# A change to a kernel

A Trainium2 kernel in raw Bass. Each change is traced through the code before it is run; then its result is given, and at the end why.

## The inputs

From the reference program:

~~~python
kernel_name = 'mk_adj_resnorm_d2_adj_r2_372e08'
_drawn_inputs = setup_inputs
def setup_inputs(seed: int=0):
    np.random.seed(seed)
    _w = jnp.asarray
    def _rec_inputs():
        import jax
        import jax.numpy as jnp
        _gk = jax.random.key(seed)
        x = -0.0004776 + 1.001 * jax.random.normal(jax.random.fold_in(_gk, 1), (1354, 512), jnp.float32)
        _a = jax.random.bernoulli(jax.random.fold_in(_gk, 2), 0.0118168, (1354, 1354))
        _a = jnp.logical_or(_a, jnp.eye(1354, dtype=bool))
        _af = _a.astype(jnp.float32)
        adj = _af
        return (x, adj)
    x, adj = _rec_inputs()
    def _L0_gnn_setup():
        import jax, jax.numpy as jnp
        import numpy as np
        N, H, E, HEADS = (1500, 512, 10000, 8)
        DK = H // HEADS
        key = jax.random.key(seed)
        k1, k2, k3, k4 = jax.random.split(key, 4)
        inst_feature = jax.random.normal(k1, (N, H), dtype=jnp.float32)
        rel_pair_index = jax.random.randint(k2, (E, 2), 0, N, dtype=jnp.int64)
        agg = jnp.zeros((N, N), dtype=jnp.float32)
        agg = agg.at[rel_pair_index[:, 0], rel_pair_index[:, 1]].set(1.0)
        agg = agg.at[jnp.arange(N), jnp.arange(N)].set(1.0)
        std = float(np.sqrt(2.0 / (H + DK)))
        Wq = jax.random.normal(k3, (H, H), dtype=jnp.float32) * std
        Wk = jax.random.normal(k4, (H, H), dtype=jnp.float32) * std
        bq = jnp.zeros((H,), dtype=jnp.float32)
        bk = jnp.zeros((H,), dtype=jnp.float32)
        return {'inst_feature': inst_feature, 'aggregator_matrix': agg, 'rel_pair_index': rel_pair_index, 'Wq': Wq, 'bq': bq, 'Wk': Wk, 'bk': bk}
    _L0_gnn_all = _L0_gnn_setup()
    _L0_gnn_in = {k: v for k, v in _L0_gnn_all.items() if k in ('rel_pair_index', 'Wq', 'bq', 'Wk', 'bk')}
    del _L0_gnn_all
    def _L1_gnn_setup():
        import jax, jax.numpy as jnp
        import numpy as np
        N = 4096
        D = 512
        def adjacent_mat(adj):
            adj = adj + jnp.eye(adj.shape[0], dtype=adj.dtype)
            deg = jnp.sum(adj, axis=1)
            dinv = jnp.where(deg > 0, deg ** (-0.5), 0.0).astype(adj.dtype)
            return dinv[:, None] * adj * dinv[None, :]
        key = jax.random.key(seed)
        k1, k2 = jax.random.split(key)
        x = jax.random.normal(k1, (N, D), dtype=jnp.float32)
        Coefficient2 = 1e-08 * jnp.ones((N, N), dtype=jnp.float32)
        A = jax.random.uniform(k2, (N, N), dtype=jnp.float32)
        return {'x': x, 'Coefficient2': Coefficient2, 'A': A}
    _L1_gnn_all = _L1_gnn_setup()
    _L1_gnn_in = {k: v for k, v in _L1_gnn_all.items() if k in ()}
    del _L1_gnn_all
    return {'x': x, 'adj': adj, 'L0_gnn_rel_pair_index': _L0_gnn_in['rel_pair_index'], 'L0_gnn_Wq': _L0_gnn_in['Wq'], 'L0_gnn_bq': _L0_gnn_in['bq'], 'L0_gnn_Wk': _L0_gnn_in['Wk'], 'L0_gnn_bk': _L0_gnn_in['bk']}
def setup_inputs(seed=0):
    import zlib
    import numpy as np
    out = dict(_drawn_inputs(seed))
    spreads = {'L0_gnn_bq': (0.0, 0.8), 'L0_gnn_bk': (0.0, 0.8)}
    factors = {'L0_gnn_Wq': 4.81, 'L0_gnn_Wk': 4.595}
    for name, (base, spread) in spreads.items():
        noise = np.random.default_rng([zlib.crc32(name.encode()), seed]).standard_normal(out[name].shape)
        drawn = base * np.exp(spread * noise) if base else spread * noise
        out[name] = jnp.asarray(drawn.astype(out[name].dtype))
    for name, factor in factors.items():
        out[name] = (out[name] * factor).astype(out[name].dtype)
    return out
~~~

## The kernel

This version passes the check below. Parts that the changes do not touch are left out, as marked.

~~~python
import concourse.bass as bass
from concourse import mybir
from concourse.alu_op_type import AluOpType as ALU
from contextlib import ExitStack, contextmanager
import numpy as np
ACT = mybir.ActivationFunctionType
AX = mybir.AxisListType
f32, bf16, f16, i32 = mybir.dt.float32, mybir.dt.bfloat16, mybir.dt.float16, mybir.dt.int32
P = 128
N, H = 1354, 512
HEADS = 8
DK = H // HEADS
E = 10000
C = -(-N // P)
NP = C * P
TAIL = N - (C - 1) * P
EC = -(-E // P)
EFULL = E // EC
EREST = E - EFULL * EC
HC = H // P
STAGES = 3
DIAG = 1e-7
EPS = 1e-5
E_ZERO = float(np.exp(-DIAG))
FAR = 1e30
XS, ZS = 2048.0, 64.0
EXPONENT = 0x7F800000
TOP = 127 + 14 + 127
GROUP_A = list(range(0, 6))
GROUP_B = list(range(6, C))
LEFT_B = [8, 9, 10, 6, 7]
X_LOADS = [(0, 4), (4, 7), (7, 9), (9, C)]
BLOCK = 16
ECP = -(-EC // BLOCK) * BLOCK
HU = H + 3
PARTS = [(0, 6), (6, 8), (8, C)]
TWO_WAY = [(0, 6), (6, C - 1), (C - 1, C)]
TAIL_ROWS = [(0, 64), (64, TAIL)]
STORED = 16 * (C - 1 + len(TAIL_ROWS))
AHEAD = list(range(0, 5))
KEPT = [(0, 64), (64, 72), (72, EC)]
PLACED = [(0, 16), (16, 32), (32, 48), (48, 64), (64, 72), (72, EC)]
ROWS_V = (3,)
STAGE_T = [("u", 0), ("u", 1), ("u", 2), ("u", 3), ("bm", 0), ("bm", 1), ("bm", 2), ("bm", 3), ("bm", 4), ("stage", 0), ("stage", 1)]
STAGE_R = [("stage", 2), ("work", 0), ("work", 1), ("work", 2), ("stage", 0), ("stage", 1), ("stage", 2), ("work", 0), ("work", 1), ("work", 2), ("stage", 0)]
ROWS_S = tuple(r for r in range(C) if r not in ROWS_V)
SUB, OBJ, USED, SUB1, KEY = range(5)
EX_S, EX_0, EX_D, EX_N = 1, 1 + HEADS, 1 + 2 * HEADS, 1 + 3 * HEADS
ONE, FIRST = range(2)
SHARE, W_SELF, CHANGE, C_OWN, ONCE = range(5)
NS = 300
class Steps:
    def __init__(self, eng, sem, base=0, by=1):
        self.eng, self.sem, self.base, self.by, self.n = eng, sem, base, by, 0
    def __call__(self, instruction):
        instruction.then_inc(self.sem, self.by)
        self.n += self.by
        self.eng.wait_ge(self.sem, self.base + self.n)
PACK_STEPS, SCORE_STEPS, ROW_STEPS, LOOP2_STEPS, SUM_STEPS, LOOP3_STEPS = 4, 3, 9, 7, 4, 14
LOOP4_STEPS, TOTAL_STEPS = 17, 2
def build(nc, x, adj, adj_t, pairs, wq_t, bq, wk_t, bk, out):
    ctx = ExitStack()
    with ctx:
        ctx.enter_context(nc.allow_non_contiguous_dma(reason="the adjacency's diagonal"))
        def sb(name, shape, dt):
            return ctx.enter_context(nc.sbuf_tensor(name, shape, dt))
        def sem(name):
            return ctx.enter_context(nc.semaphore(name))
        at = sb("at", [P, C, NP], f16)
        bm = sb("bm", [P, C, NP], f16)
        xs = sb("xs", [P, C, H], f32)
        u = sb("u", [P, C, HU], f32)
        terms = sb("terms", [P, 2, C, H], f16)
        work = sb("work", [P, ECP * P], f16)
        stage = sb("stage", [P, STAGES * NP], f32)
        gath_t = sb("gath_t", [P, 2, HC, P], f32)
        biases = sb("biases", [1, 2, H], f32)
        slot_cols = sb("slot_cols", [P, P, BLOCK], f16)
        rank16 = sb("rank16", [P, ECP], f16)
        def onehot(lo, hi):
            return work[:, lo * P:hi * P].rearrange("p (s c) -> p s c", s=P)
        words = work[:, :].bitcast(f32)
        prod = words[:, 0:H]
        k_sb = words[:, H:2 * H]
        own = words[:, 2 * H:3 * H]
# ... lines 86 to 95 left out
        def staged(place):
            home, slot = place
            if home == "bm":
                return bm[:, 2 * slot:2 * slot + 2, 0:N].bitcast(f32)
            step = NP if home == "stage" else N
            return homes[home][:, slot * step:slot * step + N].rearrange("p (w n) -> p w n", w=2)
        def node_rows(i):
            return [(0, P)] if i < C - 1 else TAIL_ROWS
        def halves(row):
            return row.rearrange("p (w n) -> p w n", w=2)
        def landed(i):
            return 16 * len(node_rows(i))
        def columns_in(eng, k):
            eng.wait_ge(col_in[k], landed(k))
        def rows_in(eng, r):
            eng.wait_ge(row_in[r], landed(r))
        w_sb = stage[:, 0:2 * HC * H].rearrange("p (w c n) -> p w c n", w=2, c=HC)
        z_staged = stage[:, 0:8 * H].bitcast(f16).rearrange("p (s k d) -> p s k d", s=2, k=8)
        def z_term(s, k):
            return z_staged[:, s, k, :] if k < 8 else terms[:, s, k, :]
        spare = xs[:, :, :].rearrange("p c d -> p (c d)")
        homes_of = [0]
        def home(n):
            homes_of[0] += n
            assert homes_of[0] <= C * H
            return spare[:, homes_of[0] - n:homes_of[0]]
# ... lines 122 to 132 left out
        slot_row = sb("slot_row", [P, P], f16)
        slot_id = sb("slot_id", [P, EC], f32)
        raw = sb("raw", [P, EC, 2], i32)
        pf = sb("pf", [P, EC, 2], f32)
        pg = sb("pg", [P, EC, 2], f32)
        ok = sb("ok", [P, EC], f32)
        ok2 = sb("ok2", [P, EC], f32)
        at_idx = sb("at_idx", [P, EC], i32)
        kept = sb("kept", [P, EC], f32)
        code = sb("code", [P, EC, 3], f16)
        rank = sb("rank", [P, EC], f32)
        onecol = sb("onecol", [P, EC], f32)
        total16 = sb("total16", [P, len(KEPT)], f16)
        before16 = sb("before16", [P, len(KEPT)], f16)
        base = sb("base", [P, len(KEPT) + 1], f32)
        count_i = sb("count_i", [P, 2], i32)
        tiles_i = sb("tiles_i", [P, 1], i32)
        slots = sb("slots", [P, EC, 5], f32)
        scores = sb("scores", [P, EC, 3 * HEADS], f32)
        exps = sb("exps", [P, EC, EX_N], f32)
        firsts = sb("firsts", [P, EC, 2], f32)
        coefs = sb("coefs", [P, EC, 5], f32)
        first_i = sb("first_i", [P, 2], i32)
        eighth = sb("eighth", [P, 1], f32)
# ... lines 157 to 172 left out
        n_once = sb("n_once", [P, 1], f32)
        left = sb("left", [P, 1], f32)
        pre = sb("pre", [P, HEADS], f32)
        gain = sb("gain", [P, HEADS], f32)
        lose = sb("lose", [P, HEADS], f32)
        zz = sb("zz", [P, HEADS], f32)
        junk = sb("junk", [P, 3, HEADS], f32)
        coef = sb("coef", [P, 5], f32)
        norm = sb("norm", [P, 6], f32)
        spot = sb("spot", [P, 3], f32)
        spot_i = sb("spot_i", [P, 1], i32)
        one_z = sb("one_z", [P, C], f32)
        ratio = sb("ratio", [P, C], f32)
        a_ii = sb("a_ii", [P, C], f32)
        row_a = sb("row_a", [P, C], f32)
        col_a = sb("col_a", [P, C], f32)
        squares = sb("squares", [P, 2, C], f32)
        roots = sb("roots", [P, 2, C], f32)
        inverse = sb("inverse", [P, 2, C], f32)
        dinv_x = sb("dinv_x", [P, C], f32)
        dinv_z = sb("dinv_z", [P, C], f32)
        peak = sb("peak", [P, 6], f32)
        peak_i = sb("peak_i", [P, 2], i32)
        two16 = sb("two16", [P, P], f16)
        scale = sb("scale", [P, 2], f32)
        stats = sb("stats", [P, C, 6], f32)
        mv = sb("mv", [P, C, 2], f32)
        std = sb("std", [P, C], f32)
        rstd = sb("rstd", [P, C], f32)
        nmr = sb("nmr", [P, C], f32)
        warm = sb("warm", [P, 1], f32)
        eps_c = sb("eps_c", [P, 1], f32)
        ps = ctx.enter_context(nc.psum_tensor("ps", [P, 8, 512], f32))
        u_rows = nc.dram_tensor("u_rows", [N, HU], f32).ap()
        x1_rows = nc.dram_tensor("x1_rows", [N + P, H], f32).ap()
        bm_rows = nc.dram_tensor("bm_rows", [N, NP], f16).ap()
        pads = sem("pads")
        pairs_in = sem("pairs_in")
        x_in = [sem("x_in0"), sem("x_in1"), sem("x_in2"), sem("x_in3")]
        bias_in = sem("bias_in")
        w_in = sem("w_in")
        col_in = [sem(f"col_in{k}") for k in range(C)]
        row_in = [sem(f"row_in{r}") for r in range(C)]
        at_even = sem("at_even")
        at_odd = sem("at_odd")
        consts = sem("consts")
        pool_step = sem("pool_step")
        pool_passed = sem("pool_passed")
        idx_ready = sem("idx_ready")
        kept_in = [sem(f"kept_in{b}") for b in range(len(KEPT))]
        peak_found = sem("peak_found")
        peak_row = sem("peak_row")
        scale_ready = sem("scale_ready")
        x_hi = sem("x_hi")
        x_lo = sem("x_lo")
        ax_done = sem("ax_done")
        ax_out = sem("ax_out")
        ax_read = sem("ax_read")
        pads_s = sem("pads_s")
        rows_s = sem("rows_s")
        rows_v = sem("rows_v")
        bm_ready = sem("bm_ready")
        deg_ready = sem("deg_ready")
        root_ready = sem("root_ready")
        v_step = sem("v_step")
        v_passed = sem("v_passed")
        total_in = sem("total_in")
        l1_ranked = sem("l1_ranked")
        base_done = sem("base_done")
        tiles_ready = sem("tiles_ready")
        counts_ready = sem("counts_ready")
        u_stored = sem("u_stored")
        bm_stored = sem("bm_stored")
        x1_stored = sem("x1_stored")
        l1_step = sem("l1_step")
        score_step = sem("score_step")
        l1_onehot = sem("l1_onehot")
        l1_packed = sem("l1_packed")
        first_idx = sem("first_idx")
        eighth_ready = sem("eighth_ready")
        l1_slots = sem("l1_slots")
        idx_taken = sem("idx_taken")
        l1_sub = sem("l1_sub")
        l1_obj = sem("l1_obj")
        t_sub = sem("t_sub")
        t_obj = sem("t_obj")
        l1_turned = sem("l1_turned")
        l1_turned_sb = sem("l1_turned_sb")
        l1_k = sem("l1_k")
        l1_q = sem("l1_q")
        l1_k_sb = sem("l1_k_sb")
        l1_tile = sem("l1_tile")
        l2_step = sem("l2_step")
        row_step = sem("row_step")
        id_copied = sem("id_copied")
        id_row = sem("id_row")
        id_read = sem("id_read")
        away_ready = sem("away_ready")
        once_ready = sem("once_ready")
# ... lines 272 to 334 left out
        x_rows = x[0:(C - 1) * P, :].rearrange("(c p) d -> p c d", p=P)
        adj_flat = adj_t.rearrange("a b -> (a b)").rearrange("(n o) -> n o", o=1)
        def ax_bank(i):
            return i if i < 8 else i - 8
        def bx_bank(i):
            return i % 5
        def rows_cast(eng, r):
            if r in ROWS_V:
                eng.wait_ge(rows_v, ROWS_V.index(r) + 1)
            else:
                eng.wait_ge(rows_s, ROWS_S.index(r) + 1)
        @contextmanager
        def later(eng, tiles, passed=None):
            with eng.Fori(0, tiles) as t:
                with eng.If(t > 0):
                    yield t
                    if passed is not None:
                        eng.sem_inc(passed, 1)
        def loop_tiles(eng):
            eng.wait_ge(tiles_ready, 1)
            return eng.value_load(tiles_i[0:1, 0:1], min_val=1, max_val=EC)
        block = ctx.enter_context(nc.Block())
        @block.sync
        def _(sp):
            sp.wait_ge(pads, 1)
            sp.dma_start(raw[0:EFULL, :, :], pairs[0:EFULL * EC, :].rearrange("(p c) two -> p c two", c=EC)).then_inc(pairs_in, 16)
            sp.dma_start(raw[EFULL:EFULL + 1, 0:EREST, :],
                         pairs[EFULL * EC:E, :].rearrange("(p c) two -> p c two", p=1)).then_inc(pairs_in, 16)
            sp.wait_ge(pads, 2)
            for (lo, hi), arrived in zip(X_LOADS, x_in):
                full = min(hi, C - 1)
                sp.dma_start(xs[:, lo:full, :], x_rows[:, lo:full, :]).then_inc(arrived, 16)
# ... lines 367 to 382 left out
            def bm_out(m):
                sp.wait_ge(bm_ready, m + 1)
                for i in range(*TWO_WAY[m]):
                    for a, b in node_rows(i):
                        sp.dma_start(bm_rows[i * P + a:i * P + b, :], bm[a:b, i, :]).then_inc(bm_stored, 16)
            bm_out(0)
            sp.wait_ge(rows_s, len(ROWS_S))
            sp.dma_start(w_sb[:, 0, :, :], wq_t.rearrange("(c p) n -> p c n", p=P)).then_inc(w_in, 16)
            sp.dma_start(w_sb[:, 1, :, :], wk_t.rearrange("(c p) n -> p c n", p=P)).then_inc(w_in, 16)
            for m, (lo, hi) in enumerate(PARTS):
                sp.wait_ge(counts_ready, m + 1)
                for i in range(lo, hi):
                    for a, b in node_rows(i):
                        sp.dma_start(u_rows[i * P + a:i * P + b, :], u[a:b, i, :]).then_inc(u_stored, 16)
                if m == 0:
                    bm_out(1)
                    bm_out(2)
                for i in range(lo, hi):
                    sp.wait_ge(x1_ready, i + 1)
                    for a, b in node_rows(i):
                        sp.dma_start(x1_rows[i * P + a:i * P + b, :], xs[a:b, i, :]).then_inc(x1_stored, 16)
            tiles = loop_tiles(sp)
            sp.wait_ge(x1_fixed, tiles * 16)
            sp.sem_inc(s_passed, 1)
            sp.wait_ge(xt_lo, C)
            for i in range(C):
                for a, b in node_rows(i):
                    sp.dma_start(xs[a:b, i, :], x1_rows[i * P + a:i * P + b, :]).then_inc(x1_in, 16)
            for i in range(C):
                sp.wait_ge(scaled, i + 1)
                for a, b in node_rows(i):
                    sp.dma_start(out[i * P + a:i * P + b, :], xs[a:b, i, :]).then_inc(out_done, 16)
            sp.wait_ge(out_done, STORED)
        @block.gpsimd
        def _(pool):
            step = Steps(pool, pool_step)
            for t in (ident, ident16, above16):
                v = 1.0 if t is above16 else 0.0
                pool.memset(t[:, :], v).then_inc(pool_step, 1)
                step.n += 1
            pool.wait_ge(pool_step, step.n)
            for t in (ident, ident16):
                pool.affine_select(out=t[:, :], in_=t[:, :], compare_op=ALU.not_equal, fill=1.0, base=0,
                                   pattern=[[-1, P]], channel_multiplier=1).then_inc(consts, 1)
            pool.affine_select(out=above16[:, :], in_=above16[:, :], compare_op=ALU.is_gt, fill=0.0, base=0,
                               pattern=[[1, P]], channel_multiplier=-1).then_inc(consts, 1)
            imp = dict(allow_small_or_imprecise_dtypes=True)
            pool.iota(slot_row[:, :], pattern=[[1, P]], base=1, channel_multiplier=0, **imp).then_inc(consts, 1)
            pool.iota(slot_id[:, :], pattern=[[P, EC]], base=0, channel_multiplier=1, **imp).then_inc(consts, 1)
            pool.iota(slot_col[:, :], pattern=[[1, P]], base=0, channel_multiplier=0, **imp).then_inc(consts, 1)
            pool.wait_ge(idx_ready, 1)
            for (lo, hi), landed_in in zip(KEPT, kept_in):
                for c in range(lo, hi):
                    pool.indirect_dma_start(out=kept[:, c:c + 1], out_offset=None, in_=adj_flat,
                                            in_offset=bass.IndirectOffsetOnAxis(ap=at_idx[:, c:c + 1], axis=0)).then_inc(landed_in, 16)
            pool.wait_ge(xt_lo, C)
            pool.wait_ge(x1_stored, STORED)
            def pool_wait(signal, value):
                pool.wait_ge(signal, value)
                pool.sem_inc(pool_passed, 1)
            def gather(dst, matrix, index, done):
                pool.indirect_dma_start(out=dst, out_offset=None, in_=matrix,
                                        in_offset=bass.IndirectOffsetOnAxis(ap=index, axis=0)).then_inc(done, 16)
            def take_indices(t, into, signal, n):
                pool.tensor_copy(into[:, :], slots[:, bass.ds(t, 1), 0:2].rearrange("p o f -> p (o f)")).then_inc(signal, 1)
                pool_wait(signal, n)
            def gather_rows(index):
                gather(own_u, u_rows, index[:, 0:1], l4_own)
                gather(row_x0, x1_rows[0:N, :], index[:, 0:1], l4_x0)
            pool_wait(u_stored, STORED)
            pool_wait(bm_stored, STORED)
            pool_wait(first_idx, 1)
            gather(x_obj, x, first_i[:, 1:2], t_obj)
            gather(x_own, x, first_i[:, 0:1], t_sub)
            gather_rows(first_i)
            tiles = loop_tiles(pool)
            pool_wait(l1_slots, tiles * 2)
            gather(bm_e, bm_rows, first_i[:, 0:1], l4_bm)
            with later(pool, tiles) as t:
                take_indices(t, so_i, idx_taken, t)
                gather(gath[:, 1, :], x, so_i[:, 1:2], l1_obj)
                gather(gath[:, 0, :], x, so_i[:, 0:1], l1_sub)
                pool_wait(l1_tile, t + 1)
            with later(pool, tiles) as t:
                pool_wait(l3_tile, t)
                take_indices(t, row_i, u_idx, t)
                gather(own_u, u_rows, row_i[:, 0:1], l3_u)
            pool_wait(l3_tile, tiles)
            def scatter(t):
                pool_wait(l4_x1, t + 1)
                pool.indirect_dma_start(out=x1_rows, out_offset=bass.IndirectOffsetOnAxis(ap=spot_i[:, 0:1], axis=0),
                                        in_=moved, in_offset=None).then_inc(x1_fixed, 16)
                pool_wait(x1_fixed, t * 16 + 16)
                pool.sem_inc(row_free, 1)
            def objects(turn, o):
                take_indices(o, so_i, obj_idx, turn)
                gather(gath[:, 1, :], x, so_i[:, 1:2], l4_obj)
                pool_wait(l4_sum, turn + 1)
            with later(pool, tiles) as o:
                objects(o, o)
            scatter(0)
            with later(pool, tiles) as t:
                pool_wait(l4_tile, t)
                take_indices(t, row_i, row_idx, t)
                gather_rows(row_i)
                gather(bm_e, bm_rows, row_i[:, 0:1], l4_bm)
                gather(x_own, x, row_i[:, 0:1], l4_sub)
                with pool.Fori(0, tiles) as o:
                    objects(t * tiles + o, o)
                scatter(t)
        @block.scalar
        def _(act):
# ... lines 495 to 510 left out
            def ax_evacuate(n, i):
                act.wait_ge(ax_done, n + 1)
                act.activation(u[:, i, 0:H], ps[:, ax_bank(i), :], ACT.Copy, scale=scale[:, 1:2]).then_inc(ax_out, 1)
            def adj_rows(r):
                rows = P if r < C - 1 else TAIL
                rows_in(act, r)
                if r == 0:
                    act.wait_ge(at_odd, 5)
                if r == C - 1:
                    act.wait_ge(pads, 8)
                act.activation(halves(bm[0:rows, r, 0:N]), staged(STAGE_R[r])[0:rows, :, :], ACT.Copy,
                               accum_out=row_a[0:rows, r:r + 1]).then_inc(rows_s, 1)
            def roots_of(m):
                lo, hi = PARTS[m]
                act.wait_ge(var0, m + 1)
                act.activation(roots[:, :, lo:hi], squares[:, :, lo:hi], ACT.Sqrt).then_inc(std0, 1)
            def norm_and_high(i):
                act.activation(xs[:, i, :], xs[:, i, :], ACT.Identity, scale=inverse[:, 0, i:i + 1],
                               bias=nmr[:, i:i + 1]).then_inc(x1_ready, 1)
                if i < C - 1:
                    act.wait_ge(ax_read, i + 1)
                else:
                    act.wait_ge(ax_done, C)
                act.wait_ge(x1_ready, i + 1)
                act.activation(terms[:, 0, i, :], xs[:, i, :], ACT.Copy, scale=dinv_x[:, i:i + 1]).then_inc(xt_hi, 1)
# ... lines 536 to 546 left out
            for i in GROUP_A:
                norm_and_high(i)
            for n, i in enumerate(LEFT_B):
                ax_evacuate(len(GROUP_A) + n, i)
            for m in (1, 2):
                roots_of(m)
# ... lines 553 to 555 left out
            def bx_evacuate(i):
                act.wait_ge(bx_done, i + 1)
                act.activation(u[:, i, 0:H], ps[:, bx_bank(i), :], ACT.Copy).then_inc(bx_out, 1)
# ... lines 559 to 563 left out
            def turned(t, factor):
                for w in (1, 0):
                    act.wait_ge(l1_turned, 2 * t + 2 - w)
                    act.activation(gath_t[:, w, :, :], ps[:, 7, :].rearrange("p (c s) -> p c s", c=HC), ACT.Copy).then_inc(l1_turned_sb, 1)
                act.wait_ge(l1_k, t + 1)
                act.activation(k_sb, ps[:, 6, :], ACT.Copy, scale=factor).then_inc(l1_k_sb, 1)
            def exponentials(t, e):
                act.wait_ge(l2_arg, t + 1)
                act.activation(e, e, ACT.Exp, scale=-1.0).then_inc(l2_exp, 1)
            def row_root(t):
                act.wait_ge(l4_var, t + 1)
                act.activation(norm[:, 2:3], norm[:, 1:2], ACT.Sqrt, bias=eps_c[:, 0:1]).then_inc(l4_root, 1)
# ... lines 576 to 601 left out
        def _(pe):
            def together_step(k, first, last, bank_free, ready, matrix, done, chunks=GROUP_A, bank_of=lambda i: i):
                ready(k)
                for i in chunks:
                    if first:
                        bank_free(i)
                    for s in range(2):
                        m = pe.matmul(ps[:, bank_of(i), :], matrix[:, k, i * P:(i + 1) * P], z_term(s, k),
                                      start=first and s == 0, stop=last and s == 1)
                    if last:
                        m.then_inc(done, 1)
                return m
            def in_turn(first, last, bank_free, bank_of, matrix, done):
                def one_chunk(i):
                    bank_free(i)
                    for k in range(C):
                        for s in range(2):
                            m = pe.matmul(ps[:, bass.ds(bank_of(i), 1), :].rearrange("p o d -> p (o d)"),
                                          matrix[:, k, bass.ts(i, P)], z_term(s, k),
                                          start=(k == 0 and s == 0), stop=(k == C - 1 and s == 1))
                    m.then_inc(done, 1)
# ... lines 623 to 630 left out
            def together(chunks, after, bank_of, bank_free, ready, matrix, done, read=None, between=None):
                def step(k, first, last):
                    ready(k)
                    for i in chunks if first else after:
                        if first:
                            bank_free(i)
                        for s in range(2):
                            m = pe.matmul(ps[:, bank_of(i), :], matrix[:, bass.ds(k, 1), i * P:(i + 1) * P].rearrange("p o n -> p (o n)"),
                                          terms[:, s, bass.ds(k, 1), :].rearrange("p o d -> p (o d)"),
                                          start=first and s == 0, stop=last and s == 1)
                        if last:
# ... lines 642 to 651 left out
            def bank_left(i):
                if i >= 8:
                    pe.wait_ge(ax_out, ax_bank(i) + 1)
            together(GROUP_B, LEFT_B, ax_bank, bank_left, lambda k: None, at, ax_done, ax_read)
            def bank_left_again(i):
                pe.wait_ge(ax_out, len(GROUP_A) if i >= 3 else len(GROUP_A) + 1 + i)
            def bx_chunk(i, lo=0, hi=C):
                if lo == 0:
                    pe.wait_ge(bx_out, i - 4)
                for k in range(lo, hi):
                    for s in range(2):
                        m = pe.matmul(ps[:, bx_bank(i), :], bm[:, k, i * P:(i + 1) * P], terms[:, s, k, :],
                                      start=(k == 0 and s == 0), stop=(k == C - 1 and s == 1))
                if hi == C:
                    m.then_inc(bx_done, 1)
            def ranks_of(b):
                pe.wait_ge(total_in, b + 1)
                if b:
                    pe.matmul(ps[:, 5, b:b + 1], ones16[:, :], before16[:, b:b + 1], start=True, stop=False)
                pe.matmul(ps[:, 5, b:b + 1], above16[:, :], total16[:, b:b + 1], start=(b == 0), stop=True).then_inc(base_done, 1)
            def pack(b, t=0):
                lo, hi = PLACED[b]
                pe.wait_ge(l1_onehot, t * len(PLACED) + b + 1)
                for c in range(lo, hi):
                    m = pe.matmul(ps[:, 7, 0:3], onehot(lo, hi)[:, :, c - lo], code[:, c, :], start=(c == 0), stop=(c == EC - 1))
                if hi == EC:
                    m.then_inc(l1_packed, 1)
            def first_ranks():
                pe.wait_ge(ax_out, C)
                ranks_of(0)
            pe.wait_ge(bm_ready, 3)
            together([3, 4, 0, 1, 2], AHEAD, lambda i: i, bank_left_again, lambda k: pe.wait_ge(xt_lo, k + 1), bm, bx_done,
                     between=first_ranks)
            last = len(KEPT) - 1
            bx_chunk(5)
            ranks_of(1)
# ... lines 688 to 696 left out
            def id_rows(sub1, key):
                pe.transpose(ps[:, 5, 0:P], sub1.to_broadcast([P, P]), ident[:, :])
                pe.transpose(ps[:, 5, P:2 * P], key.to_broadcast([P, P]), ident[:, :]).then_inc(id_row, 1)
            def bias_of(w):
                return pe.matmul(ps[:, 5 + w, :], ones[0:1, :], biases[0:1, w, :], start=True, stop=False)
            def turn_rows(w, rows):
                for c in range(HC):
                    m = pe.transpose(ps[:, 7, c * P:(c + 1) * P], rows[:, c * P:(c + 1) * P], ident[:, :])
                m.then_inc(l1_turned, 1)
            def project(w, lo, hi, done=None):
                for c in range(lo, hi):
                    m = pe.matmul(ps[:, 5 + w, :], gath_t[:, w, c, :], w_sb[:, w, c, :], start=False, stop=(c == HC - 1))
                if done is not None:
                    m.then_inc(done, 1)
# ... lines 711 to 713 left out
            with later(pe, tiles) as t:
                for b in range(len(PLACED)):
                    pack(b, t)
            pe.wait_ge(l1_slots, 2)
# ... lines 718 to 735 left out
            def away_rows():
                for g in range(2):
                    pe.matmul(ps[:, 6 + g, :], ident_b[:, :], away[:, :].rearrange("p (o s) -> p o s", o=1).to_broadcast([P, 4, P]),
                              start=True, stop=False)
            def score_rows(column):
                for h in range(HEADS):
                    m = pe.matmul(ps[:, 6 + h // 4, (h % 4) * P:(h % 4 + 1) * P], column(h).to_broadcast([P, P]), ident[:, :],
                                  is_transpose=True, start=False, stop=h % 4 == 3)
                    if h % 4 == 3:
                        m.then_inc(s_row, 1)
# ... lines 746 to 764 left out
            def row_turn(turn):
                pe.wait_ge(id_copied, turn)
                id_rows(other[:, 0:1], other[:, 1:2])
                pe.wait_ge(away_ready, turn + 1)
                away_rows()
                score_rows(lambda h: s_other[:, h:h + 1])
# ... lines 771 to 780 left out
            def sum_turn(turn, column, first):
                pe.transpose(ps[:, 7, 0:P], column.to_broadcast([P, P]), ident[:, :]).then_inc(l3_row, 1)
                pe.wait_ge(l3_same, turn)
                pe.matmul(ps[:, 5, 0:1 + HEADS], same[:, :], ex_other[:, :], start=first, stop=True, skip_group_check=True).then_inc(l3_sum, 1)
# ... lines 785 to 796 left out
            def total_turn(turn, column, first):
                pe.transpose(ps[:, 5, 0:P], column.to_broadcast([P, P]), ident[:, :]).then_inc(l4_row, 1)
                pe.wait_ge(l4_obj, turn * 16)
                pe.wait_ge(l4_same, turn + 1)
                pe.matmul(ps[:, 6, :], same[:, :], gath[:, 1, :], start=first, stop=True, skip_group_check=True).then_inc(l4_sum, 1)
# ... lines 802 to 804 left out
            def change_product(c, done, added, before):
                if c >= 2:
                    pe.wait_ge(added, before + c - 1)
                for s in range(2):
                    m = pe.matmul(ps[:, 6 + c % 2, :], bm_e[:, c * P:(c + 1) * P], dz[:, s, :], start=(s == 0), stop=(s == 1))
                m.then_inc(done, 1)
# ... lines 811 to 824 left out
            def bank_taken(i):
                if i == 0:
                    pe.wait_ge(last_chunk, 1)
                elif i < 5:
                    pe.wait_ge(bx_out, i + 6)
# ... lines 830 to 838 left out
        def _(dve):
# ... lines 840 to 849 left out
            main(dve.scalar_tensor_tensor(ok2[:, :], pf[:, :, 1], float(N), pf[:, :, 0], ALU.mult, ALU.add))
            dve.tensor_scalar(at_idx[:, :], ok2[:, :], 0.0, float(N * N - 1), ALU.max, ALU.min).then_inc(idx_ready, 1)
            dve.memset(bm[:, C - 1, :], 0.0).then_inc(pads, 1)
            dve.memset(row_a[:, C - 1:C], 0.0).then_inc(pads, 1)
# ... lines 854 to 872 left out
            def pieces(n):
                (lo, hi), arrived = X_LOADS[n], x_in[n]
                dve.wait_ge(arrived, 16 if hi < C else 16 + landed(C - 1))
                dve.tensor_reduce(peak[:, 1 + n:2 + n], xs[:, lo:hi, :].rearrange("p c d -> p (c d)"), AX.X, ALU.max,
                                  apply_absolute_value=True).then_inc(v_step, 1)
                main.n += 1
            pieces(0)
            main(dve.tensor_tensor(ok[:, :], pg[:, :, 0], pg[:, :, 1], ALU.mult))
            main(dve.tensor_tensor(ok2[:, :], pf[:, :, 0], pf[:, :, 1], ALU.not_equal))
            for n in range(1, len(X_LOADS)):
                pieces(n)
            dve.wait_ge(v_step, main.n)
            dve.tensor_reduce(peak[:, 0:1], peak[:, 1:1 + len(X_LOADS)], AX.X, ALU.max).then_inc(peak_found, 1)
            dve.wait_ge(peak_row, 1)
            main(dve.tensor_reduce(peak[:, 5:6], ps[:, 7, 0:P], AX.X, ALU.max))
# ... lines 888 to 911 left out
            def dense_finish(m):
                lo, hi = PARTS[m]
                dve.wait_ge(std0, m + 1)
                main(dve.reciprocal(inverse[:, :, lo:hi], roots[:, :, lo:hi]))
                dve.tensor_scalar(dinv_x[:, lo:hi], inverse[:, 1, lo:hi], XS, None, ALU.mult).then_inc(v_step, 1)
                dve.tensor_scalar(dinv_z[:, lo:hi], inverse[:, 1, lo:hi], 0.5 * ZS / XS, None, ALU.mult).then_inc(v_step, 1)
                dve.scalar_tensor_tensor(nmr[:, lo:hi], mv[:, lo:hi, 0], -1.0, inverse[:, 0, lo:hi], ALU.mult, ALU.mult).then_inc(v_step, 1)
                dve.tensor_scalar(u[:, lo:hi, H + 2], inverse[:, 1, lo:hi], XS, None, ALU.mult).then_inc(v_step, 1)
                main.n += 4
                dve.wait_ge(v_step, main.n)
                dve.sem_inc(nmr_ready, 1)
                dve.sem_inc(counts_ready, 1)
            def low_term(i):
                dve.wait_ge(xt_hi, i + 1)
                dve.scalar_tensor_tensor(terms[:, 1, i, :], xs[:, i, :], dinv_x[:, i:i + 1], terms[:, 0, i, :],
                                         ALU.mult, ALU.subtract).then_inc(xt_lo, 1)
            def two_way(first, last):
                for r in range(first, last):
                    if r in ROWS_V:
                        rows_in(dve, r)
                        dve.tensor_scalar(halves(bm[:, r, 0:N]), staged(STAGE_R[r]), 1.0, 0.0, ALU.mult, ALU.add,
                                          accum_out=row_a[:, r:r + 1]).then_inc(rows_v, 1)
                    rows_cast(dve, r)
                    dve.tensor_tensor(bm[:, r, :], bm[:, r, :], at[:, r, :], ALU.add).then_inc(v_step, 1)
                    main.n += 1
            def blocks(matrix, lo, hi):
                if hi - lo == 1:
                    return matrix[:, lo:hi, lo * P:hi * P]
                flat = matrix[:, :, :].rearrange("p c n -> p (c n)")
                return flat[:, lo * (NP + P):hi * (NP + P)].rearrange("p (c n) -> p c n", n=NP + P)[:, :, 0:P]
            def each(square, n):
                return square[:, :].rearrange("p (o s) -> p o s", o=1).to_broadcast([P, n, P])
            def add_identity(lo, hi):
                dve.wait_ge(v_step, main.n)
                dve.tensor_tensor(blocks(bm, lo, hi), blocks(bm, lo, hi), each(two16, hi - lo), ALU.add).then_inc(bm_ready, 1)
            def own_entries(lo, hi):
                own = gath_t[:, :, :, :].rearrange("p w c s -> p (w c s)").bitcast(f16)[:, 0:(hi - lo) * P].rearrange("p (c s) -> p c s", s=P)
                main(dve.tensor_tensor(own, blocks(at, lo, hi), each(ident16, hi - lo), ALU.mult))
                main(dve.tensor_reduce(a_ii[:, lo:hi], own, AX.X, ALU.add))
            def dense_rows(m):
# ... lines 952 to 954 left out
                main(dve.tensor_tensor(row_a[:, lo:hi], row_a[:, lo:hi], a_ii[:, lo:hi], ALU.subtract))
                dve.tensor_copy(u[:, lo:hi, H], row_a[:, lo:hi]).then_inc(v_step, 1)
                dve.tensor_copy(u[:, lo:hi, H + 1], a_ii[:, lo:hi]).then_inc(v_step, 1)
                dve.tensor_scalar(squares[:, 1, lo:hi], col_a[:, lo:hi], 0.5, 1.0, ALU.mult, ALU.add).then_inc(v_step, 1)
                main.n += 3
                main(dve.tensor_scalar(one_z[:, lo:hi], row_a[:, lo:hi], E_ZERO, 1.0, ALU.mult, ALU.add))
                main(dve.tensor_scalar(ratio[:, lo:hi], one_z[:, lo:hi], 1.0, 1.0 / E_ZERO, ALU.add, ALU.mult))
                main(dve.tensor_tensor(ratio[:, lo:hi], ratio[:, lo:hi], a_ii[:, lo:hi], ALU.subtract))
                dve.wait_ge(x_lo, C)
                for i in range(lo, hi):
                    dve.wait_ge(ax_out, i + 1 if i < len(GROUP_A) else len(GROUP_A) + 1 + LEFT_B.index(i))
                    dve.scalar_tensor_tensor(xs[:, i, :], xs[:, i, :], ratio[:, i:i + 1], u[:, i, 0:H], ALU.mult, ALU.add).then_inc(v_step, 1)
                main.n += hi - lo
                for i in range(lo, hi):
                    dve.wait_ge(v_step, main.n)
                    dve.bn_stats(stats[:, i, :], xs[:, i, :]).then_inc(v_step, 1)
                main.n += hi - lo
                for i in range(lo, hi):
                    dve.wait_ge(v_step, main.n)
                    dve.bn_aggr(mv[:, i, :], stats[:, i, :]).then_inc(v_step, 1)
                main.n += hi - lo
                main(dve.tensor_scalar(one_z[:, lo:hi], one_z[:, lo:hi], EPS ** 0.5 / E_ZERO, None, ALU.mult))
                main(dve.tensor_tensor(one_z[:, lo:hi], one_z[:, lo:hi], one_z[:, lo:hi], ALU.mult))
                dve.tensor_tensor(squares[:, 0, lo:hi], mv[:, lo:hi, 1], one_z[:, lo:hi], ALU.add).then_inc(var0, 1)
            def low_terms(first, last):
                for i in range(first, last):
                    low_term(i)
            dve.wait_ge(pads, 10)
            dve.wait_ge(pads_s, 3)
            dve.wait_ge(at_even, 6)
            dve.wait_ge(at_odd, 5)
            for lo, hi in TWO_WAY:
                own_entries(lo, hi)
            two_way(0, 6)
            add_identity(*TWO_WAY[0])
            dense_rows(0)
            dense_finish(0)
            two_way(6, C)
            add_identity(*TWO_WAY[1])
            add_identity(*TWO_WAY[2])
            low_terms(0, 6)
            dense_rows(1)
            dense_finish(1)
            dense_rows(2)
            low_terms(6, 8)
            dense_finish(2)
            low_terms(8, C)
            def totals(b):
                lo, hi = KEPT[b]
                dve.wait_ge(kept_in[b], 16 * (hi - lo))
                main(dve.scalar_tensor_tensor(ok[:, lo:hi], kept[:, lo:hi], 1.0, ok[:, lo:hi], ALU.is_equal, ALU.mult))
                main(dve.tensor_tensor_scan(rank[:, lo:hi], onecol[:, lo:hi], ok[:, lo:hi], 0.0, ALU.mult, ALU.add))
                dve.tensor_copy(total16[:, b:b + 1], rank[:, hi - 1:hi]).then_inc(total_in, 1)
                if b + 1 < len(KEPT):
                    dve.wait_ge(total_in, b + 1)
                    main(dve.tensor_tensor(before16[:, b + 1:b + 2], before16[:, b:b + 1], total16[:, b:b + 1], ALU.add))
            def ranked(b):
                lo, hi = KEPT[b]
                main(dve.scalar_tensor_tensor(rank[:, lo:hi], rank[:, lo:hi], base[:, b:b + 1], ok[:, lo:hi], ALU.add, ALU.mult))
                main(dve.tensor_copy(rank16[:, lo:hi], rank[:, lo:hi]))
            def place(b):
                lo, hi = PLACED[b]
                dve.tensor_tensor(onehot(lo, hi), rank16[:, lo:hi].rearrange("p (o c) -> p o c", o=1).to_broadcast([P, P, hi - lo]),
                                  slot_cols[:, :, 0:hi - lo], ALU.is_equal).then_inc(l1_onehot, 1)
            last = len(KEPT) - 1
            main(dve.memset(before16[:, 0:1], 0.0))
            totals(0)
            dve.wait_ge(base_done, 1)
            main(dve.tensor_copy(base[:, 0:1], ps[:, 5, 0:1]))
            ranked(0)
            for b in range(4):
                place(b)
            totals(1)
            dve.wait_ge(base_done, 2)
            main(dve.tensor_copy(base[:, 1:2], ps[:, 5, 1:2]))
            ranked(1)
            place(4)
            dve.memset(scores[:, :, HEADS:2 * HEADS], 0.0).then_inc(v_step, 1)
            dve.memset(scores[:, :, 2 * HEADS:3 * HEADS], DIAG).then_inc(v_step, 1)
            dve.memset(exps[:, 0, 0:1], 1.0).then_inc(v_step, 1)
            dve.memset(ex[:, 0:1], 1.0).then_inc(v_step, 1)
            main.n += 4
            totals(last)
            dve.wait_ge(base_done, last + 2)
            main(dve.tensor_copy(base[:, last:last + 2], ps[:, 5, last:last + 2]))
            ranked(last)
            place(5)
            main(dve.tensor_scalar(count_i[:, 0:1], base[:, last + 1:last + 2], 1.0, float(P - 1), ALU.max, ALU.add))
            dve.tensor_scalar(tiles_i[:, :], count_i[:, 0:1], 7, None, ALU.logical_shift_right).then_inc(tiles_ready, 1)
            tiles = loop_tiles(dve)
            def held(t, table):
                return table[:, bass.ds(t, 1), :].rearrange("p o f -> p (o f)")
            dve.wait_ge(l1_packed, 1)
            dve.tensor_copy(first_i[:, :], ps[:, 7, 0:2]).then_inc(first_idx, 1)
            main(dve.tensor_copy(slots[:, 0, 0:3], ps[:, 7, 0:3]))
            def keys(rows, signal):
                dve.scalar_tensor_tensor(rows[:, KEY:KEY + 1], rows[:, SUB:SUB + 1], float(N), rows[:, OBJ:OBJ + 1],
                                         ALU.mult, ALU.add).then_inc(signal, 1)
                dve.tensor_scalar(rows[:, SUB1:SUB1 + 1], rows[:, SUB:SUB + 1], rows[:, USED:USED + 1], -1.0, ALU.add, ALU.add).then_inc(signal, 1)
# ... lines 1054 to 1056 left out
            with later(dve, tiles, v_passed) as t:
                step = Steps(dve, l1_step, t * PACK_STEPS)
                step(dve.tensor_scalar(rank[:, :], rank[:, :], -float(P), None, ALU.add))
                dve.tensor_copy(rank16[:, 0:EC], rank[:, :]).then_inc(l1_ranked, 1)
                dve.wait_ge(l1_ranked, t)
                for b in range(len(PLACED)):
                    place(b)
                dve.wait_ge(l1_packed, t + 1)
# ... lines 1065 to 1085 left out
            def flagged(out, n, signal):
                dve.tensor_scalar(out[:, ONE:ONE + 1], earlier[:, 1:2], 0.0, n[:, USED:USED + 1], ALU.is_equal, ALU.mult).then_inc(signal, 1)
                dve.tensor_scalar(out[:, FIRST:FIRST + 1], earlier[:, 0:1], 0.0, n[:, USED:USED + 1], ALU.is_equal, ALU.mult).then_inc(signal, 1)
# ... lines 1089 to 1092 left out
            def spots(step, rows, flag):
                step(dve.tensor_tensor(spot[:, 1:2], rows[:, SUB:SUB + 1], spot[:, 0:1], ALU.subtract))
                step(dve.scalar_tensor_tensor(spot[:, 2:3], spot[:, 1:2], flag[:, FIRST:FIRST + 1], spot[:, 0:1], ALU.mult, ALU.add))
                step(dve.tensor_copy(spot_i[:, :], spot[:, 2:3]))
# ... lines 1097 to 1100 left out
            def products(step, t, into, done):
                dve.wait_ge(l1_q, t + 1)
                dve.wait_ge(l1_k_sb, t + 1)
                step(dve.tensor_tensor(prod, ps[:, 5, :], k_sb, ALU.mult))
                dve.tensor_reduce(into, prod.rearrange("p (h d) -> p h d", h=HEADS), AX.X, ALU.add).then_inc(done, 1)
# ... lines 1106 to 1113 left out
            with later(dve, tiles, v_passed) as t:
# ... lines 1115 to 1120 left out
                dve.wait_ge(score_step, t * SCORE_STEPS + SCORE_STEPS)
                dve.tensor_scalar(scores[:, bass.ds(t, 1), 0:HEADS].rearrange("p o f -> p (o f)"), s8[:, :], so[:, USED:USED + 1], None,
                                  ALU.mult).then_inc(l1_tile, 1)
                dve.wait_ge(l1_tile, t + 1)
            def row_peaks(step, turn, into):
                dve.wait_ge(s_row, turn * 2 + 1)
                dve.tensor_reduce(into[:, 0:4], ps[:, 6, :].rearrange("p (h s) -> p h s", s=P), AX.X, ALU.max).then_inc(step.sem, 1)
                step.n += 1
                dve.wait_ge(s_row, turn * 2 + 2)
                step(dve.tensor_reduce(into[:, 4:8], ps[:, 7, :].rearrange("p (h s) -> p h s", s=P), AX.X, ALU.max))
            def others_peaks(turn, o):
                one = Steps(dve, row_step, turn * ROW_STEPS)
                dve.tensor_copy(s_other[:, :], scores[:, bass.ds(o, 1), 0:HEADS].rearrange("p o f -> p (o f)")).then_inc(row_step, 1)
                one.n += 1
                one(dve.tensor_copy(other[:, :], held(o, slots)[:, SUB1:KEY + 1]))
# ... lines 1136 to 1153 left out
            def arguments(e, base):
                return dve.scalar_tensor_tensor(e[:, EX_S:EX_N].rearrange("p (a h) -> p a h", a=3),
                                                m_new[:, :].rearrange("p (o h) -> p o h", o=1).to_broadcast([P, 3, HEADS]), DIAG,
                                                base.rearrange("p (a h) -> p a h", a=3), ALU.max, ALU.subtract)
# ... lines 1158 to 1163 left out
            with later(dve, tiles, v_passed) as t:
# ... lines 1165 to 1170 left out
                step.n = 4
                step(dve.tensor_copy(ahead[:, :], slot_id[:, bass.ds(t, 1)]))
                dve.sem_inc(v_passed, 1)
                with dve.Fori(0, tiles) as o:
# ... lines 1175 to 1184 left out
            def before_sums(e, signal):
                e_s, e_0, e_d = (e[:, a:a + HEADS] for a in (EX_S, EX_0, EX_D))
                dve.scalar_tensor_tensor(pre[:, :], e_0, left[:, :], e_d, ALU.mult, ALU.add).then_inc(signal, 1)
                dve.tensor_tensor(gain[:, :], e_0, e_s, ALU.subtract).then_inc(signal, 1)
                dve.scalar_tensor_tensor(lose[:, :], e_0, own_u[:, H + 1:H + 2], e_d, ALU.mult, ALU.subtract).then_inc(signal, 1)
            def sums_turn(turn, o):
                one = Steps(dve, sum_step, turn * SUM_STEPS)
                dve.tensor_copy(ex_other[:, :], held(o, exps)[:, 0:1 + HEADS]).then_inc(sum_step, 1)
                dve.tensor_copy(other[:, 0:1], held(o, slots)[:, SUB1:SUB1 + 1]).then_inc(sum_step, 1)
                one.n += 2
                one(dve.tensor_copy(other[:, 1:2], held(o, firsts)[:, ONE:ONE + 1]))
                dve.wait_ge(l3_row, turn)
                dve.tensor_scalar(same[:, :], ps[:, 7, 0:P], other[:, 0:1], other[:, 1:2], ALU.is_equal, ALU.mult).then_inc(l3_same, 1)
                dve.wait_ge(l3_sum, turn + 1)
                one(dve.tensor_copy(n_once[:, :], ps[:, 5, 0:1]))
                assert one.n == SUM_STEPS, one.n
            def inverse_sums(step):
                step(dve.tensor_tensor(zz[:, :], pre[:, :], ps[:, 5, 1:1 + HEADS], ALU.add))
                step(dve.reciprocal(zz[:, :], zz[:, :]))
            def weight(n, e, out):
                return dve.scalar_tensor_tensor(junk[:, n, :], e, 1.0 / HEADS, zz[:, :], ALU.mult, ALU.mult, accum_out=out)
# ... lines 1206 to 1220 left out
            def own_part(step, cf):
                step(dve.scalar_tensor_tensor(own, x_own, cf[:, C_OWN:C_OWN + 1], x_own, ALU.mult, ALU.subtract))
                step(dve.scalar_tensor_tensor(own, own_u[:, 0:H], cf[:, W_SELF:W_SELF + 1], own, ALU.mult, ALU.subtract))
# ... lines 1224 to 1259 left out
            def totals_turn(turn, o):
                one = Steps(dve, total_step, turn * TOTAL_STEPS)
                dve.tensor_copy(other[:, 0:1], held(o, slots)[:, SUB1:SUB1 + 1]).then_inc(total_step, 1)
                one.n += 1
                one(dve.tensor_copy(other[:, 1:2], held(o, coefs)[:, ONCE:ONCE + 1]))
                assert one.n == TOTAL_STEPS, one.n
                dve.wait_ge(l4_row, turn)
                dve.tensor_scalar(same[:, :], ps[:, 5, 0:P], other[:, 0:1], other[:, 1:2], ALU.is_equal, ALU.mult).then_inc(l4_same, 1)
                dve.wait_ge(l4_sum, turn + 1)
# ... lines 1269 to 1332 left out
            def finish_row(i):
                dve.wait_ge(std1, i + 1)
                main(dve.reciprocal(rstd[:, i:i + 1], std[:, i:i + 1]))
                dve.scalar_tensor_tensor(nmr[:, i:i + 1], mv[:, i, 0:1], -1.0, rstd[:, i:i + 1], ALU.mult, ALU.mult).then_inc(centred, 1)
# ... lines 1337 to 1346 left out
def kernel(x, adj, L0_gnn_rel_pair_index, L0_gnn_Wq, L0_gnn_bq, L0_gnn_Wk, L0_gnn_bk):
# ... lines 1348 to 1361 left out
    args = [nc.dram_tensor(f"in_{k}", a.shape, mybir.dt.from_np(a.dtype), kind="ExternalInput").ap() for k, a in laid_out.items()]
    out = nc.dram_tensor("out", (N, H), f32, kind="ExternalOutput").ap()
# ... lines 1364 to 1367 left out
~~~

## The check

Each version is built for the chip and then run in the instruction-level simulator with its race detector on. The run must end, and the outputs must be finite and agree with the reference within bounds. A version can fail by a data race, a semaphore race, a deadlock, NaN or inf, wrong values, a read of memory that it has not written, or a refusal by the build. The simulator fills memory that was never written with NaN and refuses most reads of bytes that still belong to an earlier tile. The race detector takes semaphore waits and drains, with what follows from them, as order. Queue order serves between TensorE's matmuls and transposes, except in the row-tile case below; on another engine it does not order a compute instruction's write after an earlier compute instruction's read, whatever the distance. It also counts as data races, when nothing orders them, two engines on one PSUM bank and 32-partition quadrant, reads included; two matmuls from different row tiles of one tiling mode into one bank and quadrant; and two Pool instructions in which different Q7 cores both read or both write the same 16 partitions, the cores being counted from each operand's start partition. A wait on an engine's compute instruction covers its earlier compute instructions. Most reads of SBUF or PSUM bytes last written under another tensor's name are refused, padding included.

## Change 1, to the kernel above

~~~diff
--- before.py
+++ after.py
@@ -33,6 +33,7 @@
 BLOCK = 16
 ECP = -(-EC // BLOCK) * BLOCK
 HU = H + 3
+IN_FLIGHT = 4
 PARTS = [(0, 6), (6, 8), (8, C)]
 TWO_WAY = [(0, 6), (6, C - 1), (C - 1, C)]
 TAIL_ROWS = [(0, 64), (64, TAIL)]
@@ -219,7 +220,7 @@
         pool_step = sem("pool_step")
         pool_passed = sem("pool_passed")
         idx_ready = sem("idx_ready")
-        kept_in = [sem(f"kept_in{b}") for b in range(len(KEPT))]
+        kept_in = [sem(f"kept_in{n}") for n in range(IN_FLIGHT)]
         peak_found = sem("peak_found")
         peak_row = sem("peak_row")
         scale_ready = sem("scale_ready")
@@ -431,10 +432,11 @@
             pool.iota(slot_id[:, :], pattern=[[P, EC]], base=0, channel_multiplier=1, **imp).then_inc(consts, 1)
             pool.iota(slot_col[:, :], pattern=[[1, P]], base=0, channel_multiplier=0, **imp).then_inc(consts, 1)
             pool.wait_ge(idx_ready, 1)
-            for (lo, hi), landed_in in zip(KEPT, kept_in):
-                for c in range(lo, hi):
-                    pool.indirect_dma_start(out=kept[:, c:c + 1], out_offset=None, in_=adj_flat,
-                                            in_offset=bass.IndirectOffsetOnAxis(ap=at_idx[:, c:c + 1], axis=0)).then_inc(landed_in, 16)
+            for c in range(EC):
+                if c >= IN_FLIGHT:
+                    pool.wait_ge(kept_in[c % IN_FLIGHT], 16 * (c // IN_FLIGHT))
+                pool.indirect_dma_start(out=kept[:, c:c + 1], out_offset=None, in_=adj_flat,
+                                        in_offset=bass.IndirectOffsetOnAxis(ap=at_idx[:, c:c + 1], axis=0)).then_inc(kept_in[c % IN_FLIGHT], 16)
             pool.wait_ge(xt_lo, C)
             pool.wait_ge(x1_stored, STORED)
             def pool_wait(signal, value):
@@ -1001,7 +1003,8 @@
             low_terms(8, C)
             def totals(b):
                 lo, hi = KEPT[b]
-                dve.wait_ge(kept_in[b], 16 * (hi - lo))
+                for n, landed_in in enumerate(kept_in):
+                    dve.wait_ge(landed_in, 16 * len(range(n, hi, IN_FLIGHT)))
                 main(dve.scalar_tensor_tensor(ok[:, lo:hi], kept[:, lo:hi], 1.0, ok[:, lo:hi], ALU.is_equal, ALU.mult))
                 main(dve.tensor_tensor_scan(rank[:, lo:hi], onecol[:, lo:hi], ok[:, lo:hi], 0.0, ALU.mult, ALU.add))
                 dve.tensor_copy(total16[:, b:b + 1], rank[:, hi - 1:hi]).then_inc(total_in, 1)
~~~

### Trace

1. The diff, hunk by hunk.
 - Constants: adds `IN_FLIGHT = 4`.
 - Semaphores: `kept_in` grows from 3 members, one per `KEPT` range, to 4, named `kept_in0` to `kept_in3`.
 - Pool: the nested loop over `KEPT` becomes one loop over `c in range(EC)`. From `c = 4` on, a wait comes in front of each indirect DMA, and the increment goes to `kept_in[c % 4]`. Buffers touched: `kept[:, c:c+1]`, `at_idx[:, c:c+1]`, `adj_flat`.
 - Vector, `totals(b)`: one wait becomes four, with values `16 * len(range(n, hi, IN_FLIGHT))`.

2. Constants. `EC = -(-10000 // 128)` is 79, and `KEPT = [(0, 64), (64, 72), (72, 79)]`. The old loop issued columns 0 to 78 in ascending order. The new one issues the same 79 columns in the same order, with the same operands. Only the signal and the added waits differ.

3. Semaphore allocation. One more semaphore is taken. The printed declarations from `pads` to `once_ready` come to 89 with the new list, the two lists of 11 included. The left-out stretch that follows is 63 lines. Even at one semaphore per line the total is about 152, under the 256 on the core, of which some are reserved. A one-line list like `col_in` could add several more. The name `kept_in3` collides with nothing printed.

4. Pool loop, first trips. `c = 0, 1, 2, 3` issue with no wait, one on each of the four semaphores, after `pool.wait_ge(idx_ready, 1)`. At `c = 4` the wait is `kept_in[0] >= 16 * 1`. Only column 0 has incremented that semaphore so far, by 16, so the wait means that column 0 has landed. `c = 7` waits for `kept_in[3] >= 16`, which is column 3.

5. Middle trip. `c = 64` waits for `kept_in[0] >= 16 * 16 = 256`. Columns 0, 4, ..., 60 are 16 DMAs, hence 256 exactly. `c = 65` waits for 256 on `kept_in[1]` from columns 1, 5, ..., 61, again 16 DMAs.

6. Last trips. `c = 78` has `78 % 4 = 2` and `78 // 4 = 19`, so it waits for 304 on `kept_in[2]`. Columns 2, 6, ..., 74 are 19 DMAs, giving 304. `c = 75` has `75 // 4 = 18`, waiting for 288 on `kept_in[3]`, and columns 3 to 71 in steps of 4 are 18. Every value asked for is the sum of what was already issued on that semaphore, so none is out of reach.

7. Could one of these waits pass on partial counts of two DMAs? The Trainium skill's page on DMA warns that two DMAs in flight on one semaphore can fill each other's count, and asks for one semaphore per in-flight slot. Here DMA `c` is issued only after `pool.wait_ge(kept_in[c % IN_FLIGHT], 16 * (c // IN_FLIGHT))` has seen the full count of DMA `c - 4`. At most one DMA is therefore in flight per semaphore, and each multiple of 16 belongs to a single column. That is the slot discipline the warning asks for.

8. Vector waits, `totals(0)`, `hi = 64`. `len(range(n, 64, 4))` is 16 for each `n`, so all four wait for 256. Could column 64's increments stand in for column 60's on `kept_in[0]`? Column 64 is not issued before Pool has seen 256 there, so its first increment follows the 256th. The wait at 256 is met by column 60's completion alone. The same gate, with columns 65, 66 and 67, covers the other three members. Reads of `kept[:, 0:64]` thus follow all 64 writes.

9. `totals(1)`, `hi = 72`: 18 DMAs per semaphore, 288 each. On `kept_in[0]` column 72 is the next issue and waits for `16 * 18 = 288`. The split is clean here as well, and columns 64 to 71 are covered.

10. `totals(2)`, `hi = 79`. For `n = 0`: 0 to 76 is 20 DMAs, 320. For `n = 1`: 1 to 77 is 20, 320. For `n = 2`: 2 to 78 is 20, 320. For `n = 3`: 3 to 75 is 19, 304. The total is 79 DMAs, which equals what Pool issues. No wait asks for a 20th on `kept_in[3]`, so the last range neither stalls nor misses a column.

11. Deadlock question: does a new Pool wait depend on something that Pool does later? The loop starts after `idx_ready`, raised by Vector with `at_idx`, early in its stream and before any `totals`. Each in-loop wait depends only on a DMA already issued by Pool. Vector reaches `totals(0)` after `low_terms(8, C)`, which needs `xt_hi` from Scalar. In the printed lines nothing on that path reads a signal that Pool raises after the gathers. Next Pool waits for `xt_lo` at `C = 11` and for `x1_stored`, exactly as before. Vector's `xt_lo` increments precede `totals(0)`, so no cycle forms.

12. Order lost with the removed lines. The old wait was `dve.wait_ge(kept_in[b], 16 * (hi - lo))`. Its only printed consumer is the `scalar_tensor_tensor` that reads `kept[:, lo:hi]` and writes `ok[:, lo:hi]`. The four new waits stand in front of that same instruction. They are cumulative, so they cover at least the same columns. `main` still carries the step to the scan, and `total_in` still goes to the tensor engine unchanged.

13. Later DMAs on the Pool queue. When Pool leaves the loop up to four gathers may still be in flight, columns 75 to 78. Their destinations are columns of `kept`, which no printed Pool line writes again, and their source indices lie in `at_idx`, whose one printed write is before `idx_ready`. The later `gather` calls write other tensors and signal other semaphores. The `first_idx` signal also comes after `totals(last)` on Vector.

14. Names and scope. `n` in `totals` is local to that function, `landed_in` does not hide the function `landed`, and `c` was already a Pool loop variable. Operand shapes are untouched, so nothing new is put before the build. Bytes of `kept` still get their first write from the same DMAs ahead of the first read.

15. Weighing. The riskiest new access is Vector's read of `kept[:, 0:64]` while gathers of columns 64 and up may be counting on the same semaphores. It is closed by `pool.wait_ge(kept_in[c % IN_FLIGHT], 16 * (c // IN_FLIGHT))`, which keeps one DMA per semaphore in flight. The left-out parts (`together`, `in_turn`, `step` and the others) are not guessed at, and the diff touches none of them. No fault was found in the printed lines, so the forecast is a pass, at some cost in gather latency.

Verdict before the run: it passes the check (chance of passing: 96 in 100).

### Result

The version passed the check.

## Why change 1 passed

A near version failed with a semaphore race:

~~~text
SemaphoreRace: Pool (I-233) waits for semaphore $136 kept_in0 >= 16, which can be met by Pool (I-221) (incremented it to 16) and also by Pool (I-230) (incremented it to 64): on hardware the wait may pass after either.
~~~

From that version to this one:

~~~diff
--- before.py
+++ after.py
@@ -221,5 +221,5 @@
         pool_passed = sem("pool_passed")
         idx_ready = sem("idx_ready")
-        kept_in = [sem(f"kept_in{b}") for b in range(len(KEPT))]
+        kept_in = [sem(f"kept_in{n}") for n in range(IN_FLIGHT)]
         peak_found = sem("peak_found")
         peak_row = sem("peak_row")
@@ -433,14 +433,9 @@
             pool.iota(slot_col[:, :], pattern=[[1, P]], base=0, channel_multiplier=0, **imp).then_inc(consts, 1)
             pool.wait_ge(idx_ready, 1)
-            def entries_landed(c):
-                for (lo, hi), landed_in in zip(KEPT, kept_in):
-                    if lo <= c < hi:
-                        pool.wait_ge(landed_in, 16 * (c - lo + 1))
-            for (lo, hi), landed_in in zip(KEPT, kept_in):
-                for c in range(lo, hi):
-                    if c >= IN_FLIGHT:
-                        entries_landed(c - IN_FLIGHT)
-                    pool.indirect_dma_start(out=kept[:, c:c + 1], out_offset=None, in_=adj_flat,
-                                            in_offset=bass.IndirectOffsetOnAxis(ap=at_idx[:, c:c + 1], axis=0)).then_inc(landed_in, 16)
+            for c in range(EC):
+                if c >= IN_FLIGHT:
+                    pool.wait_ge(kept_in[c % IN_FLIGHT], 16 * (c // IN_FLIGHT))
+                pool.indirect_dma_start(out=kept[:, c:c + 1], out_offset=None, in_=adj_flat,
+                                        in_offset=bass.IndirectOffsetOnAxis(ap=at_idx[:, c:c + 1], axis=0)).then_inc(kept_in[c % IN_FLIGHT], 16)
             pool.wait_ge(xt_lo, C)
             pool.wait_ge(x1_stored, STORED)
@@ -1009,5 +1004,6 @@
             def totals(b):
                 lo, hi = KEPT[b]
-                dve.wait_ge(kept_in[b], 16 * (hi - lo))
+                for n, landed_in in enumerate(kept_in):
+                    dve.wait_ge(landed_in, 16 * len(range(n, hi, IN_FLIGHT)))
                 main(dve.scalar_tensor_tensor(ok[:, lo:hi], kept[:, lo:hi], 1.0, ok[:, lo:hi], ALU.is_equal, ALU.mult))
                 main(dve.tensor_tensor_scan(rank[:, lo:hi], onecol[:, lo:hi], ok[:, lo:hi], 0.0, ALU.mult, ALU.add))
~~~

The easiest place to break is a wait on a gather semaphore while several gathers run. A DMA's completion raises its semaphore by 16, and the Trainium skill's DMA page says that two DMAs in flight on one semaphore can fill each other's count, and asks for one semaphore per in-flight slot. Here `pool.wait_ge(kept_in[c % IN_FLIGHT], 16 * (c // IN_FLIGHT))` stands before gather `c`, on the semaphore that gather `c - 4` used. Each semaphore therefore has at most one gather in flight.

The near version kept one semaphore per `KEPT` range. Before column 4 it waited through `entries_landed(0)` for `kept_in0 >= 16`, with columns 0 to 3 all issued on it. The message names that wait as I-233 and says that I-221 (to 16) or I-230 (to 64) can meet it; these are likely columns 0 and 3. An increment that a wait does not count, but that could meet it in place of one that it counts, races with it when it is ordered neither after the wait nor after the increments that the wait counted, and those of columns 1 to 3, each 16 like column 0's, were ordered after neither.

The same per-range semaphores also stand in the starting kernel. There Pool never waited on them, and Vector asked only for the full `16 * (hi - lo)`, which all the range's gathers must supply.

In the new `totals`, 256, 288 and then 320, 320, 320, 304 are each met by one column's gather. Where a later gather shares the semaphore, Pool's wait for that same value precedes its issue.

The trace in hindsight. The forecast was right. Step 7 decided it, by showing one gather in flight per semaphore; step 8 carried that to Vector's partial waits, and steps 9 and 10 gave the exact counts. Recounted: 89 declared semaphores, 79 gathers split 20, 20, 20 and 19, and waits of 256, 304 and 288 at columns 64, 78 and 75. Step 3 rested on an estimate over left-out declarations, and step 11 looked only at printed lines for a cycle; the pass settles both for the build and the simulator. No chip run of either version is shown.

To carry over. When a stream of DMAs is throttled or waited on part way, check that at an intermediate wait the value equals the sum through the last DMA waited for, and that the increments of every later DMA on that semaphore are ordered after the wait or after the increments that it counted. One DMA in flight per semaphore, the next issued only after that value has been seen, is one way to get this. A shared semaphore is sound when the only wait is for the full total.
